# Two-layer graph network: neighbour-max residual layer, then masked graph attention

A Trainium2 kernel in raw Bass, and a series of changes to it. Each change is traced through the code, then its result is given.

The kernel processes 8 graphs of 2048 nodes as 128 tiles of 128 rows, in a pipeline of 148 steps in which each engine runs its own instruction stream and the letters in `PHASES` say which stages a step holds. VectorE computes layer-norm statistics, picks up to 25 neighbours per node, takes their maximum and prepares the attention logits; ScalarE applies the activations and copies PSUM; TensorE does transposes and products; Pool gathers the picked feature rows from the DRAM buffer `table`; SP issues most of the other transfers. The first `NORM_LEAD` = 18 tiles are normalized up front: `first_x` and `first_h` borrow the two slots of `rows`, and `zeros`, used to clear parts of `table`, borrows `wh`. Counting semaphores order the engines, and several buffers have two slots chosen by step parity.

## The inputs

The reference program's inputs, by name, type and shape:

~~~text
x: float32 [8, 2048, 256]
adj: int32 [8, 2048, 2048]
L0_gnn_W: float32 [512, 256]
L0_gnn_b: float32 [256]
L1_gnn_W: float32 [256, 256]
L1_gnn_a: float32 [512, 1]
~~~

## The kernel

This version passes the check below.

~~~python
from contextlib import ExitStack
import concourse.bass as bass
from concourse import mybir
P = 128
GRAPHS, NODES, CH = 8, 2048, 256
PICKS = 25
TILES_PER_GRAPH = NODES // P
TILES = GRAPHS * TILES_PER_GRAPH
TABLE_ROWS = NODES + 1
TABLE_GRAPHS = 3
ZERO_RUN = (TABLE_GRAPHS - 1) * TABLE_ROWS * CH // P
ROUNDS = (PICKS + 7) // 8
GROUP = 8
GROUPS = NODES // GROUP
TOP = 8 * ROUNDS
NORM_LEAD, UPDATE_LAG, MASK_LAG, ATTEND_LAG, MULTIPLY_LAG, RESULT_LAG = 18, 2, 17, 18, 19, 20
LN_EPS = 1e-5
NEWTON_STEPS = 3
ROOT_PARTS = 2 + 3 * NEWTON_STEPS
NORM_PARTS = ROOT_PARTS + 3
KEY_PARTS = 5 + 2 * ROUNDS
ROOT_GUESS = 0x5F3759DF
LEAKY_SLOPE = 0.2
NEG_BIG = -9e15
CHUNKS = NODES // 512
PHASES = [
    (0, 2, "np", "np"),
    (2, 4, "npu", "npu"),
    (4, 16, "npu", "npu"),
    (16, 18, "npu", "npuo"),
    (18, 20, "npuoca", "npuocam"),
    (20, 22, "npuocamr", "npuocamr"),
    (22, 110, "npuocamr", "npuocamr"),
    (110, 128, "puocamr", "puocamr"),
    (128, 130, "uocamr", "uocamr"),
    (130, 132, "ocamr", "oamr"),
    (132, 144, "oamr", "oamr"),
    (144, 146, "oamr", "amr"),
    (146, 148, "mr", "r"),
]
def run_steps(eng, body):
    for first, end, even, odd in PHASES:
        if end - first == 2:
            body(first, 0, even)
            body(first + 1, 1, odd)
            continue
        with eng.Fori(0, (end - first) // 2) as pair:
            body(pair * 2 + first, 0, even)
            body(pair * 2 + (first + 1), 1, odd)
def wait(eng, sem, count):
    if not isinstance(count, int) or count > 0:
        eng.wait_ge(sem, count)
def hold(eng, sem, count):
    eng.wait_ge(sem, count)
    eng.nop(nofuse=True)
def in_slot(tile, slot):
    return (tile - slot) // 2 + 1
def graph_layers(nc, x, adj, w0, b0, w1, a1, out):
    fp32, bf16 = mybir.dt.float32, mybir.dt.bfloat16
    i32, u32 = mybir.dt.int32, mybir.dt.uint32
    ALU = mybir.AluOpType
    ACT = mybir.ActivationFunctionType
    AX = mybir.AxisListType
    x_rows = x.rearrange("g n c -> (g n) c")
    adj_rows = adj.rearrange("g n m -> (g n) m")
    out_rows = out.rearrange("g n c -> (g n) c")
    table = nc.dram_tensor("table", [TABLE_GRAPHS * TABLE_ROWS, CH], fp32, kind="Internal").ap()
    x1_rows = nc.dram_tensor("x1_rows", [GRAPHS * NODES, CH], fp32, kind="Internal").ap()
    def tile_rows(rows, tile):
        return rows[bass.ds(tile * P, P), :]
    def table_tile(tile):
        graph_slot = tile // TILES_PER_GRAPH % TABLE_GRAPHS
        return table[bass.ds(graph_slot * TABLE_ROWS + tile % TILES_PER_GRAPH * P, P), :]
    with ExitStack() as ctx:
        def sb(name, shape, dt=fp32):
            return ctx.enter_context(nc.sbuf_tensor(name, shape, dt))
        def ps(name, shape, dt=fp32):
            return ctx.enter_context(nc.psum_tensor(name, shape, dt))
        def sem(name):
            return ctx.enter_context(nc.semaphore(name))
        def sem2(name):
            return [sem(f"{name}{i}") for i in range(2)]
        ident = sb("ident", [P, P])
        ident_b = sb("ident_b", [P, P], bf16)
        ones = sb("ones", [P, P])
        byte_w = sb("byte_w", [P, P // GROUP], bf16)
        group_base = sb("group_base", [P, GROUPS])
        group_bits = sb("group_bits", [P, TOP, GROUP], i32)
        group_off = sb("group_off", [P, TOP, GROUP], i32)
        table_base = sb("table_base", [P, 9])
        w0_sb = sb("w0_sb", [P, 4, CH])
        b0_sb = sb("b0_sb", [1, CH])
        w1s = sb("w1s", [P, 2, CH + 1])
        wa = sb("wa", [P, 4])
        w2_bc = sb("w2_bc", [P, 2, P])
        ln_stats = sb("ln_stats", [P, NORM_LEAD, 6])
        ln_mv = sb("ln_mv", [P, NORM_LEAD, 2])
        ln_var = sb("ln_var", [P, NORM_LEAD])
        ln_root = sb("ln_root", [P, NORM_LEAD])
        ln_err = sb("ln_err", [P, NORM_LEAD])
        ln_scale = sb("ln_scale", [P, 2, 2])
        ln_shift = sb("ln_shift", [P, 2, 2])
        first_scale = sb("first_scale", [P, NORM_LEAD])
        first_shift = sb("first_shift", [P, NORM_LEAD])
        x_norm = sb("x_norm", [P, 2, CH])
        h_out = sb("h_out", [P, 2, CH])
        adj_pick = sb("adj_pick", [P, NODES], i32)
        is_nbr = sb("is_nbr", [P, NODES], bf16)
        is_nbr_t = sb("is_nbr_t", [P, TILES_PER_GRAPH, P], bf16)
        group_val = sb("group_val", [P, 2, GROUPS])
        top_val = sb("top_val", [P, TOP])
        top_int = sb("top_int", [P, TOP], i32)
        top_col = sb("top_col", [P, TOP], i32)
        nbr_bits = sb("nbr_bits", [P, TOP, GROUP], i32)
        col_keys = sb("col_keys", [P, TOP, GROUP])
        keys = sb("keys", [P, 2, TOP * GROUP])
        top_keys = sb("top_keys", [P, TOP])
        picks = sb("picks", [P, 2, PICKS], u32)
        rows = sb("rows", [P, 2, PICKS * CH])
        x_upd = sb("x_upd", [P, 2, CH])
        h_upd = sb("h_upd", [P, 2, CH])
        agg = sb("agg", [P, CH])
        ha_t = sb("ha_t", [P, 4, P])
        x1 = sb("x1", [P, 2, CH])
        h2 = sb("h2", [P, CH])
        h2_t = sb("h2_t", [P, 2, P])
        wh = sb("wh", [P, 2 * TILES_PER_GRAPH, CH + 1])
        s1 = sb("s1", [P, 2 * TILES_PER_GRAPH])
        s2 = sb("s2", [P, 2 * NODES])
        adj_att = sb("adj_att", [P, NODES], i32)
        off_mask = sb("off_mask", [P, NODES], bf16)
        s2_cur = sb("s2_cur", [P, NODES])
        row_max = sb("row_max", [P, 1])
        e = sb("e", [P, 2, NODES])
        neg_pre = sb("neg_pre", [P, 1])
        neg_max = sb("neg_max", [P, 2])
        prob_t = sb("prob_t", [P, CHUNKS, 4, P])
        inv_sum = sb("inv_sum", [P, 1])
        x1_att = sb("x1_att", [P, 2, CH])
        result = sb("result", [P, 2, CH])
        zeros = wh[:].rearrange("p t c -> p (t c)")[:, 0:ZERO_RUN]
        first_x = rows[:, 0, 0:NORM_LEAD * CH].rearrange("p (t c) -> p t c", c=CH)
        first_h = rows[:, 1, 0:NORM_LEAD * CH].rearrange("p (t c) -> p t c", c=CH)
        a_bc, a_prod = e[:, 0, 0:2 * CH], e[:, 0, 2 * CH:3 * CH]
        ident_zero = e[:, 1, 0:P]
        group_base_i = adj_att[:, 0:GROUPS]
        table_base_i = adj_att[:, GROUPS:GROUPS + 9]
        update_ps = ps("update_ps", [P, 512])
        y_ps, wh_ps, s2_ps = update_ps[:, 0:CH], update_ps[:, 0:CH + 1], update_ps[:, CH + 128:CH + 256]
        nbr_ps = [ps(f"nbr_ps{i}", [P, 8, P], bf16) for i in range(2)]
        byte_ps = ps("byte_ps", [P, 512])
        pt_ps = [ps(f"pt_ps{i}", [P, 4, P]) for i in range(2)]
        att_ps = ps("att_ps", [P, 512])
        weights_loaded, x_first_loaded = sem("weights_loaded"), [sem(f"x_first_loaded{i}") for i in range(3)]
        pool_made, dve_consts_made, wa_made = sem("pool_made"), sem("dve_consts_made"), sem("wa_made")
        ident_made, first_shift_made = sem("ident_made"), sem("first_shift_made")
        zeros_made, zero_stored = sem("zeros_made"), sem("zero_stored")
        x_norm_loaded, adj_pick_loaded, x_upd_loaded = sem2("x_norm_loaded"), sem("adj_pick_loaded"), sem2("x_upd_loaded")
        h_upd_loaded, adj_att_loaded, x1_att_loaded = sem2("h_upd_loaded"), sem("adj_att_loaded"), sem2("x1_att_loaded")
        rows_loaded = sem2("rows_loaded")
        h_stored, x1_stored, result_stored = sem2("h_stored"), sem2("x1_stored"), sem2("result_stored")
        dve_done = sem("dve_done")
        ln_shift_made, h_made = sem("ln_shift_made"), sem("h_made")
        nbr_made, nbr_ps_made, nbr_t_made, byte_made = sem("nbr_made"), sem("nbr_ps_made"), sem("nbr_t_made"), sem("byte_made")
        vals_made, picks_made = sem("vals_made"), sem("picks_made")
        agg_made, ha_ps_made, ha_t_made, y_made = sem("agg_made"), sem("ha_ps_made"), sem("ha_t_made"), sem("y_made")
        x1_made, h2_made, h2_ps_made, h2_t_made = sem("x1_made"), sem("h2_made"), sem("h2_ps_made"), sem("h2_t_made")
        wh_ps_made, s2_made = sem("wh_ps_made"), sem("s2_made")
        s2_cur_made, mask_made, masked_made = sem("s2_cur_made"), sem("mask_made"), sem("masked_made")
        pre_made, neg_max_made, prob_made = sem("pre_made"), sem("neg_max_made"), sem("prob_made")
        pt_ps_made, pt_made, att_made = sem("pt_ps_made"), sem("pt_made"), sem("att_made")
        result_made = sem("result_made")
        block = ctx.enter_context(nc.Block())
        @block.sync
        def _(sp):
            third = NORM_LEAD // 3
            for i, loaded in enumerate(x_first_loaded):
                sp.dma_start(first_x[:, i * third:(i + 1) * third, :],
                             x_rows[i * third * P:(i + 1) * third * P, :].rearrange("(t p) c -> p t c", p=P)
                             ).then_inc(loaded, 16)
            sp.dma_start(adj_pick[:], tile_rows(adj_rows, 0)).then_inc(adj_pick_loaded, 16)
            sp.dma_start(w1s[:, :, 0:CH], w1.rearrange("(k p) o -> p k o", p=P)).then_inc(weights_loaded, 16)
            sp.dma_start(a_bc, a1.rearrange("n a -> a n").broadcast_to([P, 2 * CH])).then_inc(weights_loaded, 16)
            sp.dma_start(w0_sb[:], w0.rearrange("(k p) o -> p k o", p=P)).then_inc(weights_loaded, 16)
            sp.dma_start(b0_sb[:], b0.rearrange("(a n) -> a n", a=1)).then_inc(weights_loaded, 16)
            sp.wait_ge(zeros_made, 1)
            sp.dma_start(table[NODES:TABLE_ROWS, :], zeros[0:1, 0:CH]).then_inc(zero_stored, 16)
            others = table[TABLE_ROWS:TABLE_GRAPHS * TABLE_ROWS, :].rearrange("r c -> (r c)")
            sp.dma_start(others.rearrange("(p f) -> p f", p=P), zeros).then_inc(zero_stored, 16)
            def store_first():
                for tile in range(NORM_LEAD):
                    if tile == TILES_PER_GRAPH:
                        sp.wait_ge(zero_stored, 32)
                        for stored in h_stored:
                            sp.wait_ge(stored, TILES_PER_GRAPH // 2 * 16)
                    sp.wait_ge(h_made, tile + 1)
                    sp.dma_start(table_tile(tile), first_h[:, tile, :]).then_inc(h_stored[tile % 2], 16)
            def step(k, slot, stages):
                nrm, upd, mask, mul = k + NORM_LEAD, k - UPDATE_LAG, k - MASK_LAG, k - MULTIPLY_LAG
                if isinstance(k, int) and k == 0:
                    store_first()
                elif "p" in stages:
                    sp.wait_ge(nbr_made, k)
                    sp.dma_start(adj_pick[:], tile_rows(adj_rows, k)).then_inc(adj_pick_loaded, 16)
                if "o" in stages:
                    wait(sp, mask_made, mask)
                    sp.dma_start(adj_att[:], tile_rows(adj_rows, mask)).then_inc(adj_att_loaded, 16)
                if "u" in stages:
                    wait(sp, x1_made, upd - 1)
                    sp.dma_start(x_upd[:, slot, :], tile_rows(x_rows, upd)).then_inc(x_upd_loaded[slot], 16)
                    wait(sp, ha_ps_made, upd - 1)
                    wait(sp, h_stored[slot], in_slot(upd, slot) * 16)
                    sp.dma_start(h_upd[:, slot, :], table_tile(upd)).then_inc(h_upd_loaded[slot], 16)
                if "n" in stages:
                    wait(sp, h_made, nrm - 1)
                    sp.dma_start(x_norm[:, slot, :], tile_rows(x_rows, nrm)).then_inc(x_norm_loaded[slot], 16)
                if "m" in stages:
                    wait(sp, result_made, mul - 1)
                    wait(sp, x1_stored[1 - slot], in_slot(mul, 1 - slot) * 16)
                    sp.dma_start(x1_att[:, 1 - slot, :], tile_rows(x1_rows, mul)).then_inc(x1_att_loaded[1 - slot], 16)
            run_steps(sp, step)
            for stored in (*h_stored, *x1_stored, *result_stored):
                sp.wait_ge(stored, TILES // 2 * 16)
            sp.wait_ge(zero_stored, 32)
        @block.gpsimd
        def _(pool):
            pool.memset(ident_zero, 0.0).then_inc(pool_made, 1)
            pool.memset(ones[:], 1.0).then_inc(pool_made, 1)
            pool.memset(byte_w[:], 0.0).then_inc(pool_made, 1)
            pool.iota(group_base_i, [[-GROUPS, GROUPS]], base=GROUPS * GROUPS, channel_multiplier=0).then_inc(pool_made, 1)
            pool.iota(table_base_i, [[0, 3], [TABLE_ROWS, TABLE_GRAPHS]], base=NODES,
                      channel_multiplier=0).then_inc(pool_made, 1)
            pool.iota(group_off[:], [[0, TOP], [1, GROUP]], base=0, channel_multiplier=0).then_inc(pool_made, 1)
            for o in range(GROUP):
                pool.memset(group_bits[:, :, o:o + 1], 1 << (GROUP - 1 - o)).then_inc(pool_made, 1)
            pool.memset(zeros, 0.0).then_inc(zeros_made, 1)
            pool.wait_ge(pool_made, 14)
            pool.affine_select(out=ident[:], in_=ident_zero, compare_op=ALU.not_equal, fill=1.0, base=0,
                               pattern=[[-1, P]], channel_multiplier=1).then_inc(pool_made, 1)
            for o in range(GROUP):
                pool.affine_select(out=byte_w[:], in_=byte_w[:], compare_op=ALU.not_equal,
                                   fill=float(1 << (GROUP - 1 - o)), base=-o,
                                   pattern=[[-GROUP, P // GROUP]], channel_multiplier=1).then_inc(pool_made, 1)
                pool.wait_ge(pool_made, 16 + o)
            pool.wait_ge(zero_stored, 32)
            def step(k, slot, stages):
                if "p" in stages:
                    graph = k // TILES_PER_GRAPH
                    for stored in h_stored:
                        pool.wait_ge(stored, (graph + 1) * (TILES_PER_GRAPH // 2 * 16))
                    if isinstance(k, int) and k == 1:
                        for stored in h_stored:
                            pool.wait_ge(stored, NORM_LEAD // 2 * 16)
                    wait(pool, agg_made, k - 1)
                    hold(pool, picks_made, k + 1)
                    for i in range(PICKS):
                        pool.indirect_dma_start(
                            out=rows[:, slot, i * CH:(i + 1) * CH], out_offset=None, in_=table,
                            in_offset=bass.IndirectOffsetOnAxis(ap=picks[:, slot, i:i + 1], axis=0),
                        ).then_inc(rows_loaded[slot], 16)
            run_steps(pool, step)
        @block.vector
        def _(dve):
            dones = [0]
            def done(instruction):
                instruction.then_inc(dve_done, 1)
                dones[0] += 1
                return dones[0]
            def after(count):
                dve.wait_ge(dve_done, count)
            def restart():
                after(dones[0])
                dve.sem_clear(dve_done)
                dones[0] = 0
            def norm_root(part, scale, columns):
                var, root, err = ln_var[:, columns], ln_root[:, columns], ln_err[:, columns]
                if part == 0:
                    return dve.tensor_scalar(var, ln_mv[:, columns, 1], LN_EPS, None, ALU.add)
                if part == 1:
                    return dve.tensor_scalar(root.bitcast(i32), var.bitcast(i32), -0.5, float(ROOT_GUESS),
                                             ALU.mult, ALU.add)
                if part % 3 == 2:
                    return dve.tensor_tensor(err, root, root, ALU.mult)
                if part % 3 == 0:
                    return dve.scalar_tensor_tensor(err, err, -0.5, var, ALU.mult, ALU.mult)
                return dve.scalar_tensor_tensor(scale if part == ROOT_PARTS - 1 else root, err, 1.5, root,
                                                ALU.add, ALU.mult)
            for tile in range(NORM_LEAD):
                if tile % (NORM_LEAD // 3) == 0:
                    dve.wait_ge(x_first_loaded[tile // (NORM_LEAD // 3)], 16)
                last = dve.bn_stats(ln_stats[:, tile, :], first_x[:, tile, :])
            done(last)
            dve.wait_ge(pool_made, 23)
            dve.tensor_copy(group_base[:], group_base_i).then_inc(dve_consts_made, 1)
            dve.tensor_copy(table_base[:], table_base_i).then_inc(dve_consts_made, 1)
            dve.tensor_copy(ident_b[:], ident[:]).then_inc(dve_consts_made, 1)
            dve.wait_ge(dve_consts_made, 3)
            restart()
            def first_norm():
                for tile in range(NORM_LEAD):
                    last = dve.bn_aggr(ln_mv[:, tile, :], ln_stats[:, tile, :])
                after(done(last))
                for part in range(ROOT_PARTS):
                    after(done(norm_root(part, first_scale[:], slice(0, NORM_LEAD))))
                dve.scalar_tensor_tensor(first_shift[:], ln_mv[:, :, 0], -1.0, first_scale[:], ALU.mult,
                                         ALU.mult).then_inc(first_shift_made, 1)
            def weight_constants():
                dve.wait_ge(weights_loaded, 64)
                for half in range(2):
                    for k in range(2):
                        n = 2 * half + k
                        after(done(dve.tensor_tensor(a_prod, w1s[:, k, 0:CH], a_bc[:, half * CH:(half + 1) * CH], ALU.mult)))
                        after(done(dve.tensor_reduce(out=wa[:, n:n + 1], in_=a_prod, axis=AX.X, op=ALU.add)))
                for k in range(2):
                    dve.tensor_copy(w1s[:, k, CH:CH + 1], wa[:, k:k + 1]).then_inc(dve_consts_made, 1)
                    dve.tensor_scalar(w2_bc[:, k, :], ones[:], wa[:, 2 + k:3 + k], None,
                                      ALU.mult).then_inc(dve_consts_made, 1)
                dve.wait_ge(zero_stored, 32)
                dve.memset(wh[:, :, CH:CH + 1], 1.0).then_inc(dve_consts_made, 1)
                dve.wait_ge(dve_consts_made, 8)
            def step(k, slot, stages):
                nrm, upd, mask = k + NORM_LEAD, k - UPDATE_LAG, k - MASK_LAG
                att, res = k - ATTEND_LAG, k - RESULT_LAG
                if "p" in stages:
                    wait(dve, nbr_ps_made, k * 2)
                    dve.wait_ge(adj_pick_loaded, (k + 1) * 16)
                    dve.tensor_scalar(is_nbr[:], adj_pick[:], 0, None, ALU.not_equal).then_inc(nbr_made, 1)
                if isinstance(k, int) and k == 0:
                    first_norm()
                def maximum(part):
                    quarter = slice(part * CH // 4, (part + 1) * CH // 4)
                    return dve.tensor_reduce(
                        out=agg[:, quarter], in_=rows[:, slot, :].rearrange("p (k c) -> p c k", c=CH)[:, quarter, :],
                        axis=AX.X, op=ALU.max)
                def group_round(part):
                    n = part // 2
                    eight, now, then = top_val[:, 8 * n:8 * n + 8], group_val[:, n % 2, :], group_val[:, 1 - n % 2, :]
                    if part % 2 == 0:
                        return done(dve.max(eight, now))
                    return done(dve.match_replace(then, eight, now, 0.0))
                def make_mask():
                    dve.wait_ge(adj_att_loaded, (mask + 1) * 16)
                    wait(dve, masked_made, mask)
                    dve.tensor_scalar(off_mask[:], adj_att[:], 0, NEG_BIG, ALU.is_le,
                                      ALU.mult).then_inc(mask_made, 1)
                if "u" in stages:
                    dve.wait_ge(rows_loaded[slot], in_slot(upd, slot) * (PICKS * 16))
                    wait(dve, ha_ps_made, upd)
                    for part in range(3):
                        maximum(part)
                    maximum(3).then_inc(agg_made, 1)
                if "p" in stages:
                    dve.wait_ge(byte_made, k + 1)
                    based = done(dve.scalar_tensor_tensor(group_val[:, 1, :], byte_ps[:, 0:GROUPS], 0.0, group_base[:],
                                                          ALU.is_gt, ALU.mult))
                if "p" in stages:
                    after(based)
                    dve.tensor_tensor(group_val[:, 0, :], group_val[:, 1, :], byte_ps[:, 0:GROUPS],
                                      ALU.add).then_inc(vals_made, 1)
                if "a" in stages:
                    dve.wait_ge(mask_made, att + 1)
                    wait(dve, pt_ps_made, (att - 1) * CHUNKS)
                    if "c" in stages:
                        dve.wait_ge(s2_cur_made, att + 1)
                    dve.nop(nofuse=True)
                    dve.tensor_tensor_reduce(out=e[:, slot, :], in0=s2_cur[:], in1=off_mask[:], scale=1.0,
                                             scalar=-3.0e38, op0=ALU.add, op1=ALU.max,
                                             accum_out=row_max[:]).then_inc(masked_made, 1)
                if "p" in stages:
                    hold(dve, vals_made, k + 1)
                    grouped = group_round(0)
                if "o" in stages:
                    make_mask()
                if "p" in stages:
                    after(grouped)
                    grouped = group_round(1)
                if "a" in stages:
                    dve.wait_ge(masked_made, att + 1)
                    pre = done(dve.tensor_scalar(neg_pre[:], row_max[:], s1[:, bass.ds(att % (2 * TILES_PER_GRAPH), 1)],
                                                 -1.0, ALU.add, ALU.mult))
                if "r" in stages:
                    dve.wait_ge(att_made, res + 1)
                    inv = done(dve.reciprocal(inv_sum[:], att_ps[:, CH:CH + 1]))
                if "p" in stages:
                    after(grouped)
                    grouped = group_round(2)
                if "n" in stages:
                    dve.wait_ge(x_norm_loaded[slot], in_slot(nrm - NORM_LEAD, slot) * 16)
                    wait(dve, h_made, nrm - 1)
                    stats = done(dve.bn_stats(ln_stats[:, 0, :], x_norm[:, slot, :]))
                if "p" in stages:
                    after(grouped)
                    grouped = group_round(3)
                if "r" in stages:
                    dve.wait_ge(x1_att_loaded[slot], in_slot(res, slot) * 16)
                    wait(dve, result_stored[slot], (in_slot(res, slot) - 1) * 16)
                    after(inv)
                    dve.scalar_tensor_tensor(result[:, slot, :], att_ps[:, 0:CH], inv_sum[:], x1_att[:, slot, :],
                                             ALU.mult, ALU.add).then_inc(result_made, 1)
                if "p" in stages:
                    for part in range(4, 2 * ROUNDS - 1):
                        after(grouped)
                        grouped = group_round(part)
                if "u" in stages:
                    dve.wait_ge(y_made, upd + 1)
                    dve.wait_ge(x_upd_loaded[slot], in_slot(upd, slot) * 16)
                    wait(dve, x1_stored[slot], (in_slot(upd, slot) - 1) * 16)
                    dve.scalar_tensor_tensor(x1[:, slot, :], y_ps, 0.0, x_upd[:, slot, :], ALU.max,
                                             ALU.add).then_inc(x1_made, 1)
                    wait(dve, h2_made, upd - 1)
                def leaky():
                    dve.wait_ge(pre_made, att + 1)
                    dve.scalar_tensor_tensor(e[:, slot, :], e[:, slot, :], LEAKY_SLOPE, e[:, slot, :], ALU.mult, ALU.max)
                    wait(dve, prob_made, att - 1)
                    after(pre)
                    dve.scalar_tensor_tensor(neg_max[:, slot:slot + 1], neg_pre[:], LEAKY_SLOPE, neg_pre[:], ALU.mult,
                                             ALU.min).then_inc(neg_max_made, 1)
                c = slice(0 if "n" in stages else 1, 2 if "u" in stages else 1)
                last_norm = last_key = 0
                def norm_part(part):
                    if part == 0:
                        if "u" not in stages:
                            return stats
                        dve.wait_ge(x1_made, upd + 1)
                        return done(dve.bn_stats(ln_stats[:, 1, :], x1[:, slot, :]))
                    after(last_norm)
                    if part == 1:
                        if "n" in stages:
                            last = dve.bn_aggr(ln_mv[:, 0, :], ln_stats[:, 0, :])
                        if "u" in stages:
                            last = dve.bn_aggr(ln_mv[:, 1, :], ln_stats[:, 1, :])
                        return done(last)
                    if part < NORM_PARTS - 1:
                        return done(norm_root(part - 2, ln_scale[:, slot, c], c))
                    dve.scalar_tensor_tensor(ln_shift[:, slot, c], ln_mv[:, c, 0], -1.0, ln_scale[:, slot, c],
                                             ALU.mult, ALU.mult).then_inc(ln_shift_made, 1)
                def key_part(part):
                    wide = [P, TOP, GROUP]
                    after(last_key)
                    if part == 0:
                        return done(dve.tensor_copy(top_int[:], top_val[:]))
                    if part == 1:
                        return done(dve.tensor_scalar(top_col[:], top_int[:], 8, 3, ALU.logical_shift_right,
                                                      ALU.logical_shift_left))
                    if part == 2:
                        return done(dve.tensor_tensor(nbr_bits[:], top_int[:].unsqueeze(2).broadcast_to(wide),
                                                      group_bits[:], ALU.bitwise_and))
                    if part == 3:
                        return done(dve.tensor_tensor(col_keys[:], top_col[:].unsqueeze(2).broadcast_to(wide),
                                                      group_off[:], ALU.subtract))
                    if part == 4:
                        return done(dve.scalar_tensor_tensor(
                            keys[:, 0, :], nbr_bits[:].rearrange("p t o -> p (t o)"), 0,
                            col_keys[:].rearrange("p t o -> p (t o)"), ALU.not_equal, ALU.mult))
                    if part < KEY_PARTS - 1:
                        n = (part - 5) // 2
                        eight, now, then = top_keys[:, 8 * n:8 * n + 8], keys[:, n % 2, :], keys[:, 1 - n % 2, :]
                        if part % 2 == 1:
                            return done(dve.max(eight, now))
                        return done(dve.match_replace(then, eight, now, 0.0))
                    dve.tensor_scalar(picks[:, slot, :], top_keys[:, 0:PICKS], -1.0,
                                      table_base[:, bass.ds(k // TILES_PER_GRAPH, 1)], ALU.mult,
                                      ALU.add).then_inc(picks_made, 1)
                if "p" in stages:
                    last_key = grouped
                for part in range(max(NORM_PARTS, KEY_PARTS)):
                    if part < KEY_PARTS and "p" in stages:
                        last_key = key_part(part)
                    if part < NORM_PARTS and ("n" in stages or "u" in stages):
                        last_norm = norm_part(part)
                    if part == 0 and "a" in stages:
                        leaky()
                if isinstance(k, int) and k == 0:
                    weight_constants()
                restart()
            run_steps(dve, step)
        @block.scalar
        def _(act):
            def first_tiles():
                act.wait_ge(first_shift_made, 1)
                for tile in range(NORM_LEAD):
                    act.activation(first_h[:, tile, :], first_x[:, tile, :], ACT.Relu,
                                   bias=first_shift[:, tile:tile + 1],
                                   scale=first_scale[:, tile:tile + 1]).then_inc(h_made, 1)
            def step(k, slot, stages):
                nrm, upd, att = k + NORM_LEAD, k - UPDATE_LAG, k - ATTEND_LAG
                mul, res = k - MULTIPLY_LAG, k - RESULT_LAG
                if "p" in stages:
                    for half in range(2):
                        act.wait_ge(nbr_ps_made, k * 2 + half + 1)
                        if half == 0:
                            wait(act, byte_made, k)
                        act.activation(is_nbr_t[:, 8 * half:8 * half + 8, :], nbr_ps[half][:],
                                       ACT.Copy).then_inc(nbr_t_made, 1)
                if isinstance(k, int) and k == 0:
                    first_tiles()
                if "c" in stages:
                    graph = att // TILES_PER_GRAPH
                    act.wait_ge(s2_made, (graph + 1) * TILES_PER_GRAPH)
                    wait(act, masked_made, att)
                    act.activation(s2_cur[:], s2[:, bass.ds(graph % 2 * NODES, NODES)],
                                   ACT.Copy).then_inc(s2_cur_made, 1)
                def copy_chunk(q):
                    act.wait_ge(pt_ps_made, mul * CHUNKS + q + 1)
                    if q == 0:
                        wait(act, att_made, mul)
                    act.activation(prob_t[:, q, :, :], pt_ps[q % 2][:], ACT.Copy).then_inc(pt_made, 1)
                def add_s1():
                    act.wait_ge(masked_made, att + 1)
                    act.activation(e[:, slot, :], e[:, slot, :], ACT.Identity,
                                   bias=s1[:, bass.ds(att % (2 * TILES_PER_GRAPH), 1)]).then_inc(pre_made, 1)
                if "u" in stages:
                    act.wait_ge(ha_ps_made, upd + 1)
                    wait(act, y_made, upd)
                    act.activation(ha_t[:].rearrange("p j n -> p (j n)"), update_ps[:], ACT.Copy).then_inc(ha_t_made, 1)
                if "u" not in stages and "a" in stages:
                    add_s1()
                if "m" in stages:
                    copy_chunk(0)
                    copy_chunk(1)
                if "u" in stages and "a" in stages:
                    add_s1()
                if "m" in stages:
                    copy_chunk(2)
                    copy_chunk(3)
                if "a" in stages:
                    act.wait_ge(neg_max_made, att + 1)
                    act.activation(e[:, slot, :], e[:, slot, :], ACT.Exp,
                                   bias=neg_max[:, slot:slot + 1]).then_inc(prob_made, 1)
                if "r" in stages:
                    act.wait_ge(result_made, res + 1)
                    act.dma_start(tile_rows(out_rows, res), result[:, slot, :]).then_inc(result_stored[slot], 16)
                if "u" in stages:
                    act.wait_ge(ln_shift_made, k + 1)
                    wait(act, h2_ps_made, upd)
                    act.activation(h2[:], x1[:, slot, :], ACT.Relu, bias=ln_shift[:, slot, 1:2],
                                   scale=ln_scale[:, slot, 1:2]).then_inc(h2_made, 1)
                    act.dma_start(tile_rows(x1_rows, upd), x1[:, slot, :]).then_inc(x1_stored[slot], 16)
                    act.wait_ge(h2_ps_made, upd + 1)
                    wait(act, wh_ps_made, upd)
                    act.activation(h2_t[:].rearrange("p j n -> p (j n)"), update_ps[:, 0:2 * P],
                                   ACT.Copy).then_inc(h2_t_made, 1)
                if "n" in stages:
                    act.wait_ge(ln_shift_made, k + 1)
                    wait(act, h_stored[slot], (in_slot(nrm, slot) - 1) * 16)
                    act.activation(h_out[:, slot, :], x_norm[:, slot, :], ACT.Relu, bias=ln_shift[:, slot, 0:1],
                                   scale=ln_scale[:, slot, 0:1]).then_inc(h_made, 1)
                    act.wait_ge(h_made, nrm + 1)
                    act.dma_start(table_tile(nrm), h_out[:, slot, :]).then_inc(h_stored[slot], 16)
                if "u" in stages:
                    place = upd % (2 * TILES_PER_GRAPH)
                    act.wait_ge(wh_ps_made, upd + 1)
                    act.activation(wh[:, bass.ds(place, 1), 0:CH], wh_ps[:, 0:CH], ACT.Copy)
                    act.activation(s1[:, bass.ds(place, 1)], wh_ps[:, CH:CH + 1], ACT.Copy)
                    act.activation(s2[:, bass.ds(place * P, P)], s2_ps, ACT.Copy).then_inc(s2_made, 1)
            run_steps(act, step)
        @block.tensor
        def _(pe):
            pe.wait_ge(pool_made, 23)
            pe.wait_ge(dve_consts_made, 3)
            def step(k, slot, stages):
                upd, mul = k - UPDATE_LAG, k - MULTIPLY_LAG
                if isinstance(k, int) and k == UPDATE_LAG:
                    pe.wait_ge(weights_loaded, 64)
                    pe.wait_ge(dve_consts_made, 8)
                if "p" in stages:
                    pe.wait_ge(nbr_made, k + 1)
                    for half in range(2):
                        wait(pe, nbr_t_made, (k - 1) * 2 + half + 1)
                        for j in range(8):
                            col = (8 * half + j) * P
                            last = pe.transpose(nbr_ps[half][:, j, :], is_nbr[:, col:col + P], ident_b[:])
                        last.then_inc(nbr_ps_made, 1)
                    wait(pe, vals_made, k)
                    pe.wait_ge(nbr_t_made, k * 2 + 2)
                    width = P // GROUP
                    for j in range(TILES_PER_GRAPH):
                        last = pe.matmul(byte_ps[:, j * width:(j + 1) * width], is_nbr_t[:, j, :], byte_w[:],
                                         start=True, stop=True)
                    last.then_inc(byte_made, 1)
                def transpose_chunk(q):
                    wait(pe, pt_made, mul * CHUNKS + q - 1)
                    for j in range(4):
                        col = (4 * q + j) * P
                        last = pe.transpose(pt_ps[q % 2][:, j, :], e[:, 1 - slot, col:col + P], ident[:])
                    last.then_inc(pt_ps_made, 1)
                def multiply_chunk(q):
                    pe.wait_ge(pt_made, mul * CHUNKS + q + 1)
                    for j in range(4):
                        node_tile = 4 * q + j
                        place = mul // TILES_PER_GRAPH % 2 * TILES_PER_GRAPH + node_tile
                        last = pe.matmul(att_ps[:, 0:CH + 1], prob_t[:, q, j, :], wh[:, bass.ds(place, 1), :],
                                         start=node_tile == 0, stop=node_tile == TILES_PER_GRAPH - 1)
                    if q == CHUNKS - 1:
                        last.then_inc(att_made, 1)
                if "m" in stages:
                    pe.wait_ge(prob_made, mul + 1)
                    transpose_chunk(0)
                    transpose_chunk(1)
                if "u" in stages:
                    wait(pe, s2_made, upd)
                    pe.wait_ge(h_upd_loaded[slot], in_slot(upd, slot) * 16)
                    pe.wait_ge(agg_made, upd + 1)
                    for j in range(4):
                        half = (h_upd[:, slot, :] if j < 2 else agg[:])[:, j % 2 * P:(j % 2 + 1) * P]
                        last = pe.transpose(update_ps[:, j * P:(j + 1) * P], half, ident[:])
                    last.then_inc(ha_ps_made, 1)
                    pe.wait_ge(ha_t_made, upd + 1)
                    for j in range(4):
                        pe.matmul(y_ps, ha_t[:, j, :], w0_sb[:, j, :], start=j == 0, stop=False)
                    pe.matmul(y_ps, ones[0:1, :], b0_sb[:], start=False, stop=True).then_inc(y_made, 1)
                if "m" in stages:
                    transpose_chunk(2)
                    wait(pe, result_made, mul)
                    multiply_chunk(0)
                    transpose_chunk(3)
                    multiply_chunk(1)
                    multiply_chunk(2)
                    multiply_chunk(3)
                if "u" in stages:
                    pe.wait_ge(h2_made, upd + 1)
                    for j in range(2):
                        last = pe.transpose(update_ps[:, j * P:(j + 1) * P], h2[:, j * P:(j + 1) * P], ident[:])
                    last.then_inc(h2_ps_made, 1)
                    pe.wait_ge(h2_t_made, upd + 1)
                    for j in range(2):
                        pe.matmul(wh_ps, h2_t[:, j, :], w1s[:, j, :], start=j == 0, stop=j == 1)
                    for j in range(2):
                        last = pe.matmul(s2_ps, w2_bc[:, j, :], h2_t[:, j, :], start=j == 0, stop=j == 1)
                    last.then_inc(wh_ps_made, 1)
            run_steps(pe, step)
_INS = ["x", "adj", "L0_gnn_W", "L0_gnn_b", "L1_gnn_W", "L1_gnn_a"]
def kernel(**inputs):
    import numpy as np
    import concourse.bacc as bacc
    from concourse.bass_utils import run_bass_kernel_spmd
    nc = bacc.Bacc("TRN2", target_bir_lowering=False, num_devices=1)
    arrays, args = {}, []
    for name in _INS:
        array = np.ascontiguousarray(inputs[name])
        arrays[name] = array
        args.append(nc.dram_tensor(name, array.shape, mybir.dt.from_np(array.dtype), kind="ExternalInput").ap())
    out = nc.dram_tensor("out", (GRAPHS, NODES, CH), mybir.dt.float32, kind="ExternalOutput").ap()
    graph_layers(nc, *args, out)
    ran = run_bass_kernel_spmd(nc, [arrays], core_ids=[0])
    return ran.results[0]["out"]
~~~

## The check

Each version is built for the chip and then run in the instruction-level simulator with its race detector on. The run must end, and the outputs must be finite and agree with the reference within bounds. A version can fail by a data race (a PSUM bank conflict among them), a semaphore race, a deadlock, NaN or inf, wrong values, a read of memory that it has not written, or a refusal by the build. The simulator fills memory that was never written with NaN and refuses most reads of bytes that still belong to an earlier tile.

## Change 1, to the kernel above

~~~diff
--- before.py
+++ after.py
@@ -197,9 +197,7 @@
                     sp.dma_start(table_tile(tile), first_h[:, tile, :]).then_inc(h_stored[tile % 2], 16)
             def step(k, slot, stages):
                 nrm, upd, mask, mul = k + NORM_LEAD, k - UPDATE_LAG, k - MASK_LAG, k - MULTIPLY_LAG
-                if isinstance(k, int) and k == 0:
-                    store_first()
-                elif "p" in stages:
+                if "p" in stages and not (isinstance(k, int) and k == 0):
                     sp.wait_ge(nbr_made, k)
                     sp.dma_start(adj_pick[:], tile_rows(adj_rows, k)).then_inc(adj_pick_loaded, 16)
                 if "o" in stages:
@@ -218,6 +216,8 @@
                     wait(sp, result_made, mul - 1)
                     wait(sp, x1_stored[1 - slot], in_slot(mul, 1 - slot) * 16)
                     sp.dma_start(x1_att[:, 1 - slot, :], tile_rows(x1_rows, mul)).then_inc(x1_att_loaded[1 - slot], 16)
+                if isinstance(k, int) and k == 0:
+                    store_first()
             run_steps(sp, step)
             for stored in (*h_stored, *x1_stored, *result_stored):
                 sp.wait_ge(stored, TILES // 2 * 16)
@@ -233,7 +233,6 @@
             pool.iota(group_off[:], [[0, TOP], [1, GROUP]], base=0, channel_multiplier=0).then_inc(pool_made, 1)
             for o in range(GROUP):
                 pool.memset(group_bits[:, :, o:o + 1], 1 << (GROUP - 1 - o)).then_inc(pool_made, 1)
-            pool.memset(zeros, 0.0).then_inc(zeros_made, 1)
             pool.wait_ge(pool_made, 14)
             pool.affine_select(out=ident[:], in_=ident_zero, compare_op=ALU.not_equal, fill=1.0, base=0,
                                pattern=[[-1, P]], channel_multiplier=1).then_inc(pool_made, 1)
@@ -242,12 +241,15 @@
                                    fill=float(1 << (GROUP - 1 - o)), base=-o,
                                    pattern=[[-GROUP, P // GROUP]], channel_multiplier=1).then_inc(pool_made, 1)
                 pool.wait_ge(pool_made, 16 + o)
+            pool.memset(zeros, 0.0).then_inc(zeros_made, 1)
             pool.wait_ge(zero_stored, 32)
             def step(k, slot, stages):
                 if "p" in stages:
                     graph = k // TILES_PER_GRAPH
                     for stored in h_stored:
                         pool.wait_ge(stored, (graph + 1) * (TILES_PER_GRAPH // 2 * 16))
+                    if isinstance(k, int) and k == 0:
+                        pool.wait_ge(h_made, NORM_LEAD)
                     if isinstance(k, int) and k == 1:
                         for stored in h_stored:
                             pool.wait_ge(stored, NORM_LEAD // 2 * 16)
~~~

In SP's step 0, `store_first` moves to the end, behind the `x_norm` load, Pool's `zeros` memset moves after the `byte_w` selects, and Pool waits for `h_made` at `NORM_LEAD` before its first gather. Two things are to be checked: whether the `zeros_made`, `zero_stored` and `h_stored` waits form no cycle, and whether every ScalarE read of `first_x` precedes the gather into `rows[:, 0]`.

Pool's memset of `zeros` now stands behind `pool.wait_ge(pool_made, 16 + o)` with `o` up to 7. All 23 increments of `pool_made` come from Pool's own earlier instructions, so `zeros_made` reaches 1. SP's prologue then issues two zero stores, 2 × 16 = 32 on `zero_stored`. In step 0 SP waits for `h_made` at 17 before the `x_norm` load; ScalarE gets there through `nbr_ps_made` and `first_norm`, and neither awaits `zero_stored` or `h_stored`. `store_first` follows, needs `h_made` up to 18, and brings each `h_stored` to 9 × 16 = 144. Pool's 128 and ScalarE's 144 are met, and no wait leads back to its own waiter.

`first_x` is 18 tiles in `rows[:, 0]`. VectorE's `bn_stats` reads end before `restart()`, ahead of step 0 and of `picks_made`. Each ScalarE read in `first_tiles` increments `h_made` once, and the nineteenth increment comes later in the same queue. Pool passes `pool.wait_ge(h_made, NORM_LEAD)`, a count of 18, before its gather at `k` = 0, so every read precedes that write.

Verdict: it passes the check.

Result: the version passed the check.

## Change 2, to the kernel above

~~~diff
--- before.py
+++ after.py
@@ -183,11 +183,11 @@
             sp.dma_start(a_bc, a1.rearrange("n a -> a n").broadcast_to([P, 2 * CH])).then_inc(weights_loaded, 16)
             sp.dma_start(w0_sb[:], w0.rearrange("(k p) o -> p k o", p=P)).then_inc(weights_loaded, 16)
             sp.dma_start(b0_sb[:], b0.rearrange("(a n) -> a n", a=1)).then_inc(weights_loaded, 16)
-            sp.wait_ge(zeros_made, 1)
-            sp.dma_start(table[NODES:TABLE_ROWS, :], zeros[0:1, 0:CH]).then_inc(zero_stored, 16)
-            others = table[TABLE_ROWS:TABLE_GRAPHS * TABLE_ROWS, :].rearrange("r c -> (r c)")
-            sp.dma_start(others.rearrange("(p f) -> p f", p=P), zeros).then_inc(zero_stored, 16)
             def store_first():
+                sp.wait_ge(zeros_made, 1)
+                sp.dma_start(table[NODES:TABLE_ROWS, :], zeros[0:1, 0:CH]).then_inc(zero_stored, 16)
+                others = table[TABLE_ROWS:TABLE_GRAPHS * TABLE_ROWS, :].rearrange("r c -> (r c)")
+                sp.dma_start(others.rearrange("(p f) -> p f", p=P), zeros).then_inc(zero_stored, 16)
                 for tile in range(NORM_LEAD):
                     if tile == TILES_PER_GRAPH:
                         sp.wait_ge(zero_stored, 32)
@@ -197,9 +197,7 @@
                     sp.dma_start(table_tile(tile), first_h[:, tile, :]).then_inc(h_stored[tile % 2], 16)
             def step(k, slot, stages):
                 nrm, upd, mask, mul = k + NORM_LEAD, k - UPDATE_LAG, k - MASK_LAG, k - MULTIPLY_LAG
-                if isinstance(k, int) and k == 0:
-                    store_first()
-                elif "p" in stages:
+                if "p" in stages and not (isinstance(k, int) and k == 0):
                     sp.wait_ge(nbr_made, k)
                     sp.dma_start(adj_pick[:], tile_rows(adj_rows, k)).then_inc(adj_pick_loaded, 16)
                 if "o" in stages:
@@ -218,6 +216,8 @@
                     wait(sp, result_made, mul - 1)
                     wait(sp, x1_stored[1 - slot], in_slot(mul, 1 - slot) * 16)
                     sp.dma_start(x1_att[:, 1 - slot, :], tile_rows(x1_rows, mul)).then_inc(x1_att_loaded[1 - slot], 16)
+                if isinstance(k, int) and k == 0:
+                    store_first()
             run_steps(sp, step)
             for stored in (*h_stored, *x1_stored, *result_stored):
                 sp.wait_ge(stored, TILES // 2 * 16)
@@ -233,7 +233,6 @@
             pool.iota(group_off[:], [[0, TOP], [1, GROUP]], base=0, channel_multiplier=0).then_inc(pool_made, 1)
             for o in range(GROUP):
                 pool.memset(group_bits[:, :, o:o + 1], 1 << (GROUP - 1 - o)).then_inc(pool_made, 1)
-            pool.memset(zeros, 0.0).then_inc(zeros_made, 1)
             pool.wait_ge(pool_made, 14)
             pool.affine_select(out=ident[:], in_=ident_zero, compare_op=ALU.not_equal, fill=1.0, base=0,
                                pattern=[[-1, P]], channel_multiplier=1).then_inc(pool_made, 1)
@@ -242,6 +241,7 @@
                                    fill=float(1 << (GROUP - 1 - o)), base=-o,
                                    pattern=[[-GROUP, P // GROUP]], channel_multiplier=1).then_inc(pool_made, 1)
                 pool.wait_ge(pool_made, 16 + o)
+            pool.memset(zeros, 0.0).then_inc(zeros_made, 1)
             pool.wait_ge(zero_stored, 32)
             def step(k, slot, stages):
                 if "p" in stages:
~~~

The zero stores move into `store_first`, which now runs at the end of SP's step 0, after the `x_norm` load, and Pool's `zeros` memset moves after the `byte_w` selects. Two things are to be checked: whether every ScalarE read of `first_x` is ordered before Pool's first gather into `rows[:, 0]`, and whether the waits on `zeros_made` and `zero_stored` can all be met.

`first_tiles` reads 18 tiles of `first_x` from `rows[:, 0]`, with one `h_made` increment per read. Pool's 25 gathers at `k` = 0 write 25 × 256 columns of that slot, which covers all of them. Before them Pool waits for each `h_stored` at 128, eight stores per parity, which implies `h_made` at 16, and for `picks_made` at 1. VectorE raises `picks_made` after `wait(dve, h_made, nrm - 1)`, a count of 17, and after `x_norm_loaded[0]`; SP's `x_norm` load also waits for 17 and now stands ahead of `store_first`, where 18 is awaited. Of ScalarE's work `byte_made` covers only the `is_nbr_t` copies, which come before `first_tiles`. Nothing Pool awaits covers the eighteenth read, so its gather into `rows` races with that ScalarE read.

`zeros_made` needs only Pool's own 23 increments. SP reaches `store_first` through `h_made` at 17, which ScalarE raises after `first_norm`, and `first_norm` stands before VectorE's `zero_stored` wait. The two stores give 32, so these waits are all met. The unordered write to `rows` remains.

Verdict: it fails with a data race.

Result: the version failed with a data race.

~~~text
RaceCondition: Single-core race (core 0)
WRITE(rows) without proper synchronization with prior op READ(rows) which is Activation instruction #20, but this WRITE is only synchronized with Activation instructions through #19. The current op is SDMA packets on SWDGE queue 0 (qPoolDynamic) engines 0,1,2,3,4,5,6,7,8,9,10,11,12,13,14,15 (#17 on engine 0).
Prior Instruction I-4408 : ACT Activation out=[dt.float32@rows_set+10752:[[12800, 128], [1, 256]]] in=[dt.float32@rows_set+4352:[[12800, 128], [1, 256]], dt.float32@first_shift_set+17:[[18, 128], [1, 1]], dt.float32@first_scale_set+17:[[18, 128], [1, 1]], 0] func=ActivationFunctionType.Relu  update:S[h_made]++1
[cut]
~~~

## Change 3, on top of change 1

~~~diff
--- before.py
+++ after.py
@@ -183,11 +183,11 @@
             sp.dma_start(a_bc, a1.rearrange("n a -> a n").broadcast_to([P, 2 * CH])).then_inc(weights_loaded, 16)
             sp.dma_start(w0_sb[:], w0.rearrange("(k p) o -> p k o", p=P)).then_inc(weights_loaded, 16)
             sp.dma_start(b0_sb[:], b0.rearrange("(a n) -> a n", a=1)).then_inc(weights_loaded, 16)
-            sp.wait_ge(zeros_made, 1)
-            sp.dma_start(table[NODES:TABLE_ROWS, :], zeros[0:1, 0:CH]).then_inc(zero_stored, 16)
-            others = table[TABLE_ROWS:TABLE_GRAPHS * TABLE_ROWS, :].rearrange("r c -> (r c)")
-            sp.dma_start(others.rearrange("(p f) -> p f", p=P), zeros).then_inc(zero_stored, 16)
             def store_first():
+                sp.wait_ge(zeros_made, 1)
+                sp.dma_start(table[NODES:TABLE_ROWS, :], zeros[0:1, 0:CH]).then_inc(zero_stored, 16)
+                others = table[TABLE_ROWS:TABLE_GRAPHS * TABLE_ROWS, :].rearrange("r c -> (r c)")
+                sp.dma_start(others.rearrange("(p f) -> p f", p=P), zeros).then_inc(zero_stored, 16)
                 for tile in range(NORM_LEAD):
                     if tile == TILES_PER_GRAPH:
                         sp.wait_ge(zero_stored, 32)
~~~

SP's wait on `zeros_made` and its two zero stores into `table` move from the prologue into the start of `store_first`, at the end of step 0. Two things are to be checked: whether nothing that SP awaits before `store_first` itself depends on `zero_stored`, and whether the zero stores into `table` land before any feature rows stored to the same addresses and before any gather.

Before `store_first` SP now has one wait, `wait(sp, h_made, nrm - 1)`, a count of 17. ScalarE's `first_tiles` supplies it after `nbr_ps_made` at 2 and `first_shift_made` at 1. Those come from TensorE and from VectorE's `first_norm`, which need `pool_made`, `adj_pick_loaded` and `x_first_loaded`. The waits on `zero_stored` stand elsewhere: Pool's after its own memset of `zeros`, VectorE's in `weight_constants` at the end of step 0, SP's at tile 16 and after its last step. By then the `x_norm` load that VectorE needs in step 0 has been issued. Nothing ahead of the zero stores depends on them.

The stores clear row 2048 and rows 2049 to 6146 of `table`. Tiles 0 to 15 go to rows 0 to 2047, disjoint from both. Tile 16 is the first at row 2049 and stands behind `sp.wait_ge(zero_stored, 32)`, the full count of two transfers, so both have landed. ScalarE's tiles 18 and 19 wait for `h_stored` at 144, which includes tiles 16 and 17. Pool waits for 32 before its step loop, hence before any gather.

Verdict: it passes the check.

Result: the version passed the check.

## Change 4, to the kernel above

~~~diff
--- before.py
+++ after.py
@@ -289,7 +289,14 @@
                 if tile % (NORM_LEAD // 3) == 0:
                     dve.wait_ge(x_first_loaded[tile // (NORM_LEAD // 3)], 16)
                 last = dve.bn_stats(ln_stats[:, tile, :], first_x[:, tile, :])
-            done(last)
+            after(done(last))
+            for tile in range(NORM_LEAD):
+                last = dve.bn_aggr(ln_mv[:, tile, :], ln_stats[:, tile, :])
+            after(done(last))
+            for part in range(ROOT_PARTS):
+                after(done(norm_root(part, first_scale[:], slice(0, NORM_LEAD))))
+            dve.scalar_tensor_tensor(first_shift[:], ln_mv[:, :, 0], -1.0, first_scale[:], ALU.mult,
+                                     ALU.mult).then_inc(first_shift_made, 1)
             dve.wait_ge(pool_made, 23)
             dve.tensor_copy(group_base[:], group_base_i).then_inc(dve_consts_made, 1)
             dve.tensor_copy(table_base[:], table_base_i).then_inc(dve_consts_made, 1)
@@ -326,7 +333,7 @@
                     dve.wait_ge(adj_pick_loaded, (k + 1) * 16)
                     dve.tensor_scalar(is_nbr[:], adj_pick[:], 0, None, ALU.not_equal).then_inc(nbr_made, 1)
                 if isinstance(k, int) and k == 0:
-                    first_norm()
+                    weight_constants()
                 def maximum(part):
                     quarter = slice(part * CH // 4, (part + 1) * CH // 4)
                     return dve.tensor_reduce(
@@ -470,18 +477,14 @@
                         last_norm = norm_part(part)
                     if part == 0 and "a" in stages:
                         leaky()
-                if isinstance(k, int) and k == 0:
-                    weight_constants()
                 restart()
             run_steps(dve, step)
         @block.scalar
         def _(act):
-            def first_tiles():
-                act.wait_ge(first_shift_made, 1)
-                for tile in range(NORM_LEAD):
-                    act.activation(first_h[:, tile, :], first_x[:, tile, :], ACT.Relu,
-                                   bias=first_shift[:, tile:tile + 1],
-                                   scale=first_scale[:, tile:tile + 1]).then_inc(h_made, 1)
+            act.wait_ge(first_shift_made, 1)
+            for tile in range(NORM_LEAD):
+                act.activation(first_h[:, tile, :], first_x[:, tile, :], ACT.Relu, bias=first_shift[:, tile:tile + 1],
+                               scale=first_scale[:, tile:tile + 1]).then_inc(h_made, 1)
             def step(k, slot, stages):
                 nrm, upd, att = k + NORM_LEAD, k - UPDATE_LAG, k - ATTEND_LAG
                 mul, res = k - MULTIPLY_LAG, k - RESULT_LAG
@@ -492,8 +495,6 @@
                             wait(act, byte_made, k)
                         act.activation(is_nbr_t[:, 8 * half:8 * half + 8, :], nbr_ps[half][:],
                                        ACT.Copy).then_inc(nbr_t_made, 1)
-                if isinstance(k, int) and k == 0:
-                    first_tiles()
                 if "c" in stages:
                     graph = att // TILES_PER_GRAPH
                     act.wait_ge(s2_made, (graph + 1) * TILES_PER_GRAPH)
~~~

VectorE's first normalization and ScalarE's `first_h` activations move ahead of their step loops, and `weight_constants` moves from the end of VectorE's step 0 to the former place of `first_norm`. Two things are to be checked: whether the `weights_loaded` and `zero_stored` waits in `weight_constants` can be met at that point, and whether all reads of `first_x` still precede the first gather into `rows[:, 0]`.

`weight_constants` waits for `weights_loaded` at 64 and `zero_stored` at 32. SP's prologue issues four weight loads of 16 with no wait before them. It then passes `sp.wait_ge(zeros_made, 1)`, met by a Pool memset that stands ahead of Pool's first wait, and issues two zero stores of 16. None of this needs VectorE. The function adds 5 to `dve_consts_made`, 3 + 5 = 8. The prologue counts 1 + 1 + 11 = 13 on `dve_done` before `restart()` clears it; the 8 counted operations here put `based` at 9, so later counts stay consistent.

VectorE's 18 `bn_stats` reads of `first_x` end at `after(done(last))`. ScalarE waits for `first_shift_made`, which needs only `x_first_loaded` and VectorE's own work, and its 18 reads bring `h_made` to 18. SP's `store_first` opens step 0 and awaits `h_made` up to 18 before the `x_norm` load. VectorE awaits `x_norm_loaded[0]` at 16 before it raises `picks_made`, and Pool holds for `picks_made` at 1. The gather into `rows[:, 0]` follows every read.

Verdict: it passes the check.

Result: the version passed the check.
